# A change to a kernel

A Trainium2 kernel in raw Bass. Each change is traced through the code before it is run; then its result is given, and at the end why.

## The inputs

The reference program's inputs, by name, type and shape:

~~~text
x: float32 [256, 1024]
src: int32 [8192]
dst: int32 [8192]
L0_gnn_W_hh: float32 [2048, 1024]
L0_gnn_b_hh: float32 [1024]
L0_gnn_W_oo: float32 [2048, 1024]
L0_gnn_b_oo: float32 [1024]
L0_gnn_W_ho: float32 [2048, 1024]
L0_gnn_b_ho: float32 [1024]
L0_gnn_W_a: float32 [1024, 1]
L0_gnn_b_a: float32 [1]
L0_gnn_W_hn: float32 [2048, 1024]
L0_gnn_b_hn: float32 [1024]
L0_gnn_W_on: float32 [2048, 1024]
L0_gnn_b_on: float32 [1024]
L1_gnn_W: float32 [1024, 1024]
L1_gnn_a: float32 [1, 2048]
~~~

## The kernel

This version passes the check below. Parts that the changes do not touch are left out, as marked.

~~~python
from contextlib import ExitStack
import concourse.bass as bass
from concourse import mybir
P = 128
N = 256
D = 1024
E = 8192
NH = 64
E_HH, E_OO = 128, 640
E_ST = E_HH + E_OO
E_HO = E - E_ST
JH = E_HO // P
JS = JH // 2
JO = E_OO // P
Q = 64
NC = (N // Q) ** 2
U = 4
NT = -(-(JH + NC - 1) // U) * U
TURNS = NT // U
LAG = 6
KC = D // P
NS = 4
NB = 4
SLOPE, EPS_L1, EPS_LN = 0.1, 1e-5, 1e-5
BIG = 3.0e38
# ... lines 26 to 30 left out
ALU = mybir.AluOpType
ACT = mybir.ActivationFunctionType
AX = mybir.AxisListType.X
AXY = mybir.AxisListType.XY
def gnn_two_layers(nc, x, src, dst, W_hh, b_hh, W_oo, b_oo, W_ho, b_ho, W_a, b_a, W_hn, b_hn, W_on, b_on,
                   L1_W, L1_a, out):
    ctx = ExitStack()
    with ctx:
        def sb(name, shape, dt=F32, stack=ctx):
            return stack.enter_context(nc.sbuf_tensor(name, shape, dt))
        def sem(name):
            return ctx.enter_context(nc.semaphore(name))
        x_nat = sb("x_nat", [P, 2, D])
        xT_hi = sb("xT_hi", [P, KC, N], F32R)
        xT_lo = sb("xT_lo", [P, KC, N], F32R)
# ... lines 46 to 50 left out
        ident = sb("ident", [P, P])
# ... lines 52 to 60 left out
        keys = sb("keys", [P, NT, 3])
# ... lines 62 to 75 left out
        S_log = sb("S_log", [P, 3, 2, N])
        S_cnt = sb("S_cnt", [P, 3, 2, N])
        top = sb("top", [P, 2, 2])
# ... lines 79 to 81 left out
        Ao_tab = A_tab[:].rearrange("p (h k) d -> p h k d", h=2)
        Bo_tab = B_tab[:].rearrange("p (h k) d -> p h k d", h=2)
# ... lines 84 to 107 left out
        key_col = sb("key_col", [P, 2, NT], F32, sort)
        key_u8 = sb("key_u8", [NT, 2, P], U8, sort)
# ... lines 110 to 116 left out
        key_rows = sb("key_rows", [P, 2, NT * P], U8, regions)
        x_both = sb("x_both", [P, KC, 2, 2, Q], F32R, regions)
        regions.close()
        last = ExitStack()
        PT = sb("PT", [P, 2, N], F32, last)
        zT_hi = sb("zT_hi", [P, KC, N], F32R, last)
        zT_lo = sb("zT_lo", [P, KC, N], F32R, last)
        z_both = sb("z_both", [P, KC, 2, 2, Q], F32R, last)
# ... lines 125 to 130 left out
        soft = junk[:, 0, :].bitcast(F32)
        key_dram = nc.dram_tensor("key_rows_scratch", [2, NT, P], U8, kind="Internal").ap()
        ps = ctx.enter_context(nc.psum_tensor("ps", [P, 4096], F32))
        G0, G1 = ps[:, 0:2048], ps[:, 2048:4096]
        def flat(T, a=0, b=KC):
            return T[:, a:b, :].rearrange("p c n -> p (c n)")
        def bank(b):
            return ps[:, b * 512:(b + 1) * 512]
# ... lines 139 to 150 left out
        dve_done = sem("dve_done")
        setup_done = sem("setup_done")
        pe_step = sem("pe_step")
        act_step = sem("act_step")
        dve_step = sem("dve_step")
        placed = sem("placed")
        keys_out = sem("keys_out")
        keys_back = sem("keys_back")
# ... lines 159 to 168 left out
        scattered = sem("scattered")
        both_made = sem("both_made")
# ... lines 171 to 177 left out
        chunks = [(name, k + i) for name, _, k in stream for i in range(2)]
        turn = {key: n for n, key in enumerate(chunks)}
        END = {"hh": 16, "ooA": 24, "ooB": 32, "hoA": 40, "hoB": 48, "updx": 64, "upd": 80, "h1": 88}
        UX = END["hoB"] + 12
        def by_pool(n):
            return NB < n < END["hh"] and n % 3 == 2 or n >= END["hoB"] + NB and n % 4 == 3
        def lo_count(n, pool):
            return sum(by_pool(m) == pool for m in range(n + 1))
        PE_STAGES = ["xT", "ghT0", "ghT1", "totals", "perm0", "perm1", "keysT", "PT", "zT0", "zT1", "x1T", "albc", "hp"]
        ACT_STAGES = ["xT", "ghT0", "ghT1", "ooA_hi", "ooB_hi", "soft", "zT0", "zT1", "lows", "sd0", "x1T",
                      "h1_0", "h1_1", "lrelu", "elu", "sd1"]
        DVE_STAGES = ["tot", "xT", "ghT0", "ghT1", "slots", "tiles0", "steer", "D_hh", "ooA_b", "ooA_lo", "ooB_lo", "key0",
                      "tiles1", "D_oo", "keys", "key_u8", "hoA_b", "hoA_lo", "hoB_lo", "maxima", "P", "PT", "zT0",
                      "zT1", "var0", "x1", "x1T", "al", "lr", "ET", "hpn", "var1", "out"]
        def pe_at(s):
            return PE_STAGES.index(s) + 1
        def act_at(s):
            return ACT_STAGES.index(s) + 1
        def dve_at(s):
            return DVE_STAGES.index(s) + 1
        block = ctx.enter_context(nc.Block())
        @block.sync
        def _(sp):
            for k, v in enumerate((src, dst)):
                sp.dma_start(st_row[:, k, 0:E_HH], v[0:E_HH].partition_broadcast(P)).then_inc(hh_rows_in, 16)
            sp.dma_start(x_nat[:], x.rearrange("(h p) d -> p h d", p=P)).then_inc(x_in, 16)
            for n, (name, W, k) in enumerate(stream):
                if n >= NS:
                    last_of = 2 * (n - NS) + 1
                    sp.wait_ge(lo_made, lo_count(last_of, False))
                    if lo_count(last_of, True):
                        sp.wait_ge(lo_pool, lo_count(last_of, True))
                sp.dma_start(W_raw[:, n % NS, :, :], W[k * P:(k + 2) * P, :].rearrange("(i p) d -> p i d", p=P)) \
                  .then_inc(w_in[n % NS], 16)
            sp.wait_ge(dve_step, dve_at("out"))
            sp.dma_start(out.rearrange("(h p) d -> p h d", p=P), y2[:]).then_inc(out_in, 16)
            sp.wait_ge(out_in, 16)
        @block.gpsimd
        def _(pool):
            mine = [0]
            def link(ins):
                mine[0] += 1
                ins.then_inc(pool_done, 1)
                pool.wait_ge(pool_done, mine[0])
# ... lines 222 to 251 left out
            def oo_onehots(t):
                if t >= 3:
                    pool.wait_ge(gathered, t - 2)
                for k in range(2):
                    edges_of = st_row[:, k, E_HH:E_ST].rearrange("p (m t) -> p t m", t=JO)[:, t - 1, :]
                    for h in range(2):
                        ga.tensor_scalar(st_ohTr[:, t % 2, k, h, :], edges_of, pcol[:, 1 + h:2 + h], None,
                                         ALU.is_equal).then_inc(st_oh, 1)
# ... lines 260 to 272 left out
            def lows(a, b):
                for n in range(a, b):
                    if by_pool(n):
                        pool.wait_ge(hi_made, n + 1)
                        ga.tensor_tensor(W_lo[:, n % NB, :], W_raw[:, n // 2 % NS, n % 2, :],
                                         W_hi[:, n % NB, :].bitcast(F32), ALU.subtract).then_inc(lo_pool, 1)
# ... lines 279 to 287 left out
            def settle(n):
                ga.tensor_tensor(spare[0:1, n:n + 1], zero_b[0:1, 0:1], zero_b[0:1, 1:2], ALU.add)
            def ho_turn(i):
                first = isinstance(i, int)
                if not first:
                    pool.wait_ge(sc_made, 2 * U * i)
                pool.wait_ge(reduced, 1 + JO + U * (i + 1))
                if not first:
                    settle(0)
                ga.tensor_copy(keys_now[:], keys[:, 0:U, :] if first else keys[:, bass.ds(U * i, U), :])                   .then_inc(keys_staged, 1)
                pool.wait_ge(keys_staged, i + 1)
                for b in range(U):
                    if not first and b % 2 == 0:
                        pool.wait_ge(scattered, 1 + JO + U * (i - 1) + b + 2)
                        settle(1 + b)
                    ga.tensor_scalar(sc_r[:, b, 0, :], irow[:, 1:Q + 1], keys_now[:, b, 0:1],
                                     keys_now[:, b, 2:3], ALU.is_equal, ALU.mult).then_inc(sc_made, 1)
                    ga.tensor_scalar(sc_l[:, b, :], irow[:, 1:P + 1], keys_now[:, b, 1:2], None,
                                     ALU.is_equal).then_inc(sc_made, 1)
            def side_by_side(both, hi, lo, a, b):
                for q in range(2):
                    for i, part in enumerate((hi, lo) if q == 0 else (lo, hi)):
                        ins = ga.tensor_copy(both[:, a:b, q, i, :], part[:, a:b, q * Q:(q + 1) * Q])
                        if (q, i) != (1, 1):
                            link(ins)
                ins.then_inc(both_made, 1)
            pool.wait_ge(keys_out, 16)
            side_by_side(x_both, xT_hi, xT_lo, 0, KC)
            ho_turn(0)
            with pool.Fori(1, TURNS) as i:
                ho_turn(i)
            lows(END["hh"], UX)
            for s in range(2):
                pool.wait_ge(dve_step, dve_at(f"zT{s}"))
                side_by_side(z_both, zT_hi, zT_lo, 4 * s, 4 * s + 4)
                lows(UX + 2 * s, UX + 2 * s + 2)
            lows(UX + 4, len(chunks))
        @block.scalar
        def _(act):
            sa = nc.scalar
            for k, v in enumerate((src, dst)):
                act.dma_start(edges[:, k, :], v[E_ST:E].rearrange("(p j) -> p j", p=P)).then_inc(edges_in, 16)
            for k, v in enumerate((src, dst)):
                act.dma_start(st_row[:, k, E_HH:], v[E_HH:E_ST].partition_broadcast(P)).then_inc(st_rows_in, 16)
            for k, v in enumerate((src, dst)):
                act.dma_start(st_col[:, k, 0:1], v[0:E_HH].rearrange("(p j) -> p j", p=P)).then_inc(consts_in, 16)
                act.dma_start(st_col[:, k, 1:], v[E_HH:E_ST].rearrange("(p j) -> p j", p=P)).then_inc(consts_in, 16)
            act.dma_start(wa_bc[:], W_a.rearrange("d o -> (d o)").partition_broadcast(P)).then_inc(consts_in, 16)
            act.dma_start(ba_bc[:], b_a.partition_broadcast(P)).then_inc(consts_in, 16)
            act.dma_start(bias_bc[:, 0, :], b_hh.partition_broadcast(P)).then_inc(biases_in, 16)
            act.dma_start(bias_bc[:, 1, :], b_oo.partition_broadcast(P)).then_inc(biases_in, 16)
            def high(n):
                act.wait_ge(w_in[n // 2 % NS], 16 * (n // 2 // NS + 1))
                if n >= NB:
                    act.wait_ge(chunk_used, n - NB + 1)
                sa.copy(W_hi[:, n % NB, :], W_raw[:, n // 2 % NS, n % 2, :]).then_inc(hi_made, 1)
            def highs(a, b):
                for n in range(a + NB, min(b + NB, len(chunks))):
                    high(n)
            act.wait_ge(pe_step, pe_at("xT"))
            sa.copy(flat(xT_hi), G0).then_inc(act_step, 1)
            for n in range(NB):
                high(n)
            for k in range(2):
                act.wait_ge(pe_step, pe_at(f"ghT{k}"))
                sa.copy(hh_hi[:, k, :, :].rearrange("p c n -> p (c n)"), G1[:, k * D:(k + 1) * D]).then_inc(act_step, 1)
            highs(0, END["ooA"])
            act.wait_ge(dve_step, dve_at("ooA_b"))
            sa.copy(Ao_tab[:, :, 0, :], G1.rearrange("p (h d) -> p h d", h=2)).then_inc(act_step, 1)
            highs(END["ooA"], END["ooB"])
            act.wait_ge(chunk_used, END["ooB"])
            sa.copy(Bo_tab[:, :, 0, :], G0.rearrange("p (h d) -> p h d", h=2)).then_inc(act_step, 1)
            act.wait_ge(dve_step, dve_at("D_hh"))
            act.dma_start(bias_bc[:, 0, :], b_ho.partition_broadcast(P)).then_inc(biases_in, 16)
            highs(END["ooB"], END["hoA"])
            act.wait_ge(dve_step, dve_at("key_u8"))
            act.dma_start(key_dram.rearrange("k t m -> t k m"), key_u8[:]).then_inc(keys_out, 16)
            def table_high(tab, acc):
                for q in range(4):
                    r = (q % 2) * Q
                    sa.copy(tab[0:Q, q, :], acc[r:r + Q, (q // 2) * D:(q // 2 + 1) * D]).then_inc(quarter_hi, 1)
            act.wait_ge(dve_step, dve_at("hoA_b"))
            table_high(A_tab, G1)
            act.wait_ge(keys_out, 16)
            act.dma_start(key_rows[:].rearrange("p k n -> p (k n)"),
                          key_dram.rearrange("k t m -> (k t m)").partition_broadcast(P)).then_inc(keys_back, 16)
            for k in range(2):
                act.dma_start(bias_bc[:, k, :], L1_a[0, k * D:(k + 1) * D].partition_broadcast(P)) \
                   .then_inc(biases_in, 16)
            highs(END["hoA"], END["hoB"])
            act.wait_ge(chunk_used, END["hoB"])
            table_high(B_tab, G0)
            def distance(t, b):
                k = key_rows[:, :, t * P:(t + 1) * P] if isinstance(t, int) else key_rows[:, :, bass.ds(t * P, P)]
                sa.activation(oh_dist[:, b, :, :], k, ACT.Abs, bias=pcol[:, 3:4]).then_inc(dist_made, 1)
            def onehot(t, b):
                act.wait_ge(dist_made, t + 1)
                if not isinstance(t, int) or t >= 1:
                    act.wait_ge(oh_made, t)
                    act.wait_ge(gathered, JO + t - 1)
                sa.activation(oh[:, b, :, :], oh_dist[:, b, :, :], ACT.Relu, bias=1.0, scale=-1.0) \
                  .then_inc(oh_made, 1)
            act.wait_ge(keys_back, 16)
            distance(0, 0)
            onehot(0, 0)
            distance(1, 1)
            with act.Fori(1, NT // 2) as i:
                onehot(2 * i - 1, 1)
                distance(2 * i, 0)
                onehot(2 * i, 0)
                distance(2 * i + 1, 1)
            onehot(NT - 1, 1)
            act.wait_ge(gathered, JO + NT)
            act.dma_start(bn_bc[0:Q, 0, :], b_hn.partition_broadcast(Q)).then_inc(biases_in, 16)
            act.dma_start(bn_bc[Q:P, 0, :], b_on.partition_broadcast(Q)).then_inc(biases_in, 16)
            act.dma_start(bn_bc[:, 1, :], b_on.partition_broadcast(P)).then_inc(biases_in, 16)
            highs(END["hoB"], UX - NB)
            act.wait_ge(dve_step, dve_at("maxima"))
            for h in range(2):
                ins = sa.activation(S_log[:, :, h, :], S_log[:, :, h, :], ACT.Exp, bias=small[:, h:h + 1])
            ins.then_inc(act_step, 1)
            highs(UX - NB, UX)
            for s in range(2):
                act.wait_ge(pe_step, pe_at(f"zT{s}"))
                sa.copy(flat(zT_hi, 4 * s, 4 * s + 4), G0[:, 0:D]).then_inc(act_step, 1)
                highs(UX + 2 * s, UX + 2 * s + 2)
            highs(UX + 4, END["upd"])
            act.wait_ge(chunk_used, END["upd"])
            sa.copy(y2[0:Q, 0, :], G0[Q:P, D:2 * D])
            sa.copy(y2[Q:P, 0, :], G1[0:Q, 0:D]).then_inc(act_step, 1)
            act.wait_ge(dve_step, dve_at("var0"))
            sa.activation(small[:, 8:10], small[:, 4:6], ACT.Sqrt, bias=eps_ln[:, 0:1]).then_inc(act_step, 1)
            act.wait_ge(pe_step, pe_at("x1T"))
            sa.copy(flat(xT_hi), G0).then_inc(act_step, 1)
            highs(END["upd"], END["h1"])
            act.wait_ge(chunk_used, END["h1"])
            for h in range(2):
                sa.copy(h1[:, h, :], G1[:, h * D:(h + 1) * D]).then_inc(act_step, 1)
            act.wait_ge(dve_step, dve_at("lr"))
            sa.activation(PT[:], PT[:], ACT.Exp, scale=-1.0).then_inc(act_step, 1)
            act.wait_ge(dve_step, dve_at("hpn"))
            sa.activation(y2[:], y2[:], ACT.Exp).then_inc(act_step, 1)
            act.wait_ge(dve_step, dve_at("var1"))
            sa.activation(small[:, 8:10], small[:, 4:6], ACT.Sqrt, bias=eps_ln[:, 0:1]).then_inc(act_step, 1)
        @block.vector
        def _(dve):
            v = nc.vector
            mine = [0]
            def link(ins):
                mine[0] += 1
                ins.then_inc(dve_done, 1)
                dve.wait_ge(dve_done, mine[0])
            said = [0]
            def stage(name):
                assert DVE_STAGES[said[0]] == name, name
                said[0] += 1
                v.nop().then_inc(dve_step, 1)
            def low(n):
                if not by_pool(n):
                    dve.wait_ge(hi_made, n + 1)
                    v.tensor_tensor(W_lo[:, n % NB, :], W_raw[:, n // 2 % NS, n % 2, :],
                                    W_hi[:, n % NB, :].bitcast(F32), ALU.subtract).then_inc(lo_made, 1)
            def lows(a, b):
                for n in range(a, b):
                    low(n)
# ... lines 453 to 494 left out
            def tiles(s):
                link(v.tensor_tensor(tile_oh[:], slot_f[:, 0, s * JS:(s + 1) * JS].unsqueeze(2)
                                     .broadcast_to([P, JS, NT]), irow[:, 0:NT].unsqueeze(1)
                                     .broadcast_to([P, JS, NT]), ALU.is_equal))
                stage(f"tiles{s}")
            def places(s):
                link(v.tensor_tensor(pos_oh[:], slot_f[:, 1, s * JS:(s + 1) * JS].unsqueeze(2)
                                     .broadcast_to([P, JS, P]), irow[:, 0:P].unsqueeze(1)
                                     .broadcast_to([P, JS, P]), ALU.is_equal))
            def static_logit(t):
                if t == 0:
                    acc = G0[:, 0:D]
                    dve.wait_ge(chunk_used, END["hh"])
                    dve.wait_ge(biases_in, 32)
                    dve.wait_ge(consts_in, 96)
                    link(v.tensor_copy(st_colf[:], st_col[:]))
                    link(v.tensor_tensor(acc, acc, bias_bc[:, 0, :], ALU.add))
                else:
                    acc = G1[:, (t % 2) * D:(t % 2 + 1) * D]
                    dve.wait_ge(gathered, t)
                link(v.scalar_tensor_tensor(junk[:, 0, :], acc, 0.0, wa_bc[:], ALU.max, ALU.mult,
                                            accum_out=st_logit[:, t:t + 1]))
                v.nop().then_inc(reduced, 1)
            def split_logits(a, b):
                link(v.tensor_copy(part_b[:, 0, a:b], st_logit[:, a:b]))
                link(v.tensor_copy(part_f[:, 0, a:b], part_b[:, 0, a:b]))
                link(v.tensor_tensor(rest[:, a:b], st_logit[:, a:b], part_f[:, 0, a:b], ALU.subtract))
                link(v.tensor_copy(part_b[:, 1, a:b], rest[:, a:b]))
                link(v.tensor_copy(part_f[:, 1, a:b], part_b[:, 1, a:b]))
                link(v.tensor_tensor(part_f[:, 2, a:b], rest[:, a:b], part_f[:, 1, a:b], ALU.subtract))
            def static_operands(t):
                if t >= 1:
                    dve.wait_ge(scattered, t)
                v.tensor_scalar(st_scl[:], irow[:, 0:N], st_colf[:, 1, t:t + 1], None, ALU.is_equal)
                v.tensor_scalar(st_one[:], irow[:, 0:N], st_colf[:, 0, t:t + 1], None, ALU.is_equal)
                for r in range(3):
                    ins = v.tensor_scalar(st_scr[:, r, :], irow[:, 0:N], st_colf[:, 0, t:t + 1],
                                          part_f[:, r, t:t + 1], ALU.is_equal, ALU.mult)
                link(ins)
                v.nop().then_inc(st_made, 1)
            def take_sums(kind, logits, counts):
                C, L = (T[:, kind, :, :].rearrange("p h (q n) -> p (h q) n", q=counts.shape[1] // 2)
                        for T in (S_cnt, S_log))
                link(v.tensor_copy(C, counts))
                link(v.tensor_copy(L, logits))
            def mean_logits(kind):
                Cf, Lf = (T[:, kind, :, :].rearrange("p h n -> p (h n)") for T in (S_cnt, S_log))
                link(v.tensor_scalar(soft, Cf, 1.0, None, ALU.max))
                link(v.reciprocal(soft, soft))
                link(v.tensor_tensor(Lf, Lf, soft, ALU.mult))
                link(v.tensor_scalar(soft, Cf, 0.0, -BIG, ALU.is_equal, ALU.mult))
                link(v.scalar_tensor_tensor(Lf, Lf, ba_bc[:, 0:1], soft, ALU.add, ALU.add))
# ... lines 547 to 563 left out
            link(v.memset(steer[:], 0))
            for c in range(2):
                link(v.tensor_scalar(steer[0:1, 0:NT, c], tcls_i[0:1, 1 + c, :], float(D), None, ALU.mult))
            link(v.tensor_scalar(steer[0:1, LAG:, 2], tcls_i[0:1, 0, :], float(2 * Q), None, ALU.mult))
            link(v.tensor_scalar(tcls[:, 1, :], tcls_i[:, 3, :], float(Q), None, ALU.mult))
            stage("steer")
            lows(END["hh"] + NB + 4, END["ooA"] + NB)
            def add_bias(acc, k):
                for h in range(2):
                    link(v.tensor_tensor(acc[:, h * D:(h + 1) * D], acc[:, h * D:(h + 1) * D], bias_bc[:, k, :],
                                         ALU.add))
            def low_half(tab, acc):
                for h in range(2):
                    link(v.tensor_tensor(tab[:, h, 1, :], acc[:, h * D:(h + 1) * D],
                                         tab[:, h, 0, :].bitcast(F32), ALU.subtract))
            def low_quarter(tab, acc, before):
                for q in range(4):
                    r = (q % 2) * Q
                    dve.wait_ge(quarter_hi, before + q + 1)
                    link(v.tensor_tensor(tab[Q:P, q, :], acc[r:r + Q, (q // 2) * D:(q // 2 + 1) * D],
                                         tab[0:Q, q, :].bitcast(F32), ALU.subtract))
            dve.wait_ge(scattered, 1)
            take_sums(0, *(bank(b).rearrange("p (h n) -> p h n", h=2) for b in (2, 3)))
            stage("D_hh")
            dve.wait_ge(chunk_used, END["ooA"])
            add_bias(G1, 1)
            stage("ooA_b")
            low(END["ooA"] + NB)
            mean_logits(0)
            dve.wait_ge(act_step, act_at("ooA_hi"))
            low_half(Ao_tab, G1)
            stage("ooA_lo")
            lows(END["ooA"] + NB + 1, END["ooB"] + NB)
            dve.wait_ge(act_step, act_at("ooB_hi"))
            low_half(Bo_tab, G0)
            stage("ooB_lo")
            dve.wait_ge(pe_step, pe_at("perm0"))
            link(v.tensor_copy(key_col[:].rearrange("p k t -> p (k t)"), bank(4)[:, 0:2 * NT]))
            stage("key0")
            for t in range(1, 1 + JO):
                static_logit(t)
            split_logits(1, 1 + JO)
            places(1)
            tiles(1)
            for t in range(1, 1 + JO):
                low(END["ooB"] + NB + t - 1)
                static_operands(t)
            lows(END["ooB"] + NB + JO, END["hoA"] + NB)
            dve.wait_ge(scattered, 1 + JO)
            take_sums(1, *(bank(b).rearrange("p (h n) -> p h n", h=2) for b in (0, 1)))
            stage("D_oo")
            mean_logits(1)
            for h in range(2):
                link(v.tensor_reduce(top[:, 0, h:h + 1], S_log[:, 0:2, h, :], AXY, ALU.max))
            dve.wait_ge(pe_step, pe_at("perm1"))
            link(v.tensor_tensor(key_col[:].rearrange("p k t -> p (k t)"), key_col[:].rearrange("p k t -> p (k t)"),
                                 bank(3)[:, 0:2 * NT], ALU.add))
            link(v.tensor_copy(keys[:, :, 0], key_col[:, 0, :]))
            link(v.tensor_tensor(keys[:, :, 1], key_col[:, 1, :], tcls[:, 1, :], ALU.add))
            stage("keys")
            dve.wait_ge(pe_step, pe_at("keysT"))
            link(v.tensor_copy(key_u8[:].rearrange("t k m -> t (k m)"), bank(2)[0:NT, 0:2 * P]))
            stage("key_u8")
            dve.wait_ge(biases_in, 48)
            dve.wait_ge(chunk_used, END["hoA"])
            add_bias(G1, 0)
            stage("hoA_b")
            low(END["hoA"] + NB)
            low_quarter(A_tab, G1, 0)
            stage("hoA_lo")
            lows(END["hoA"] + NB + 1, END["hoB"] + NB)
            low_quarter(B_tab, G0, 4)
            stage("hoB_lo")
            def reduce_tile(t, b):
                acc = G1[:, (b % 2) * D:(b % 2 + 1) * D]
                dve.wait_ge(gathered, JO + 1 + t)
                v.scalar_tensor_tensor(junk[:, b % 2, :], acc, 0.0, wa_bc[:], ALU.max, ALU.mult,
                                       accum_out=keys[:, t:t + 1, 2] if isinstance(t, int) else
                                       keys[:, bass.ds(t, 1), 2]).then_inc(reduced, 1)
            def ones_tile(t, b, peeled):
                if not peeled or t >= U:
                    dve.wait_ge(scattered, 1 + JO + t - U + 1)
                v.tensor_scalar(sc_r[:, b, 1, :], irow[:, 1:Q + 1], keys[:, t:t + 1, 0] if peeled else
                                keys[:, bass.ds(t, 1), 0], None, ALU.is_equal).then_inc(ones_made, 1)
            for t in range(2 * U):
                reduce_tile(t, t % U)
                if t >= U:
                    ones_tile(t - U, t % U, True)
            with dve.Fori(2, TURNS) as i:
                for b in range(U):
                    reduce_tile(U * i + b, b)
                    ones_tile(U * i + b - U, b, False)
            for t in range(NT - U, NT):
                ones_tile(t, t % U, True)
            dve.wait_ge(reduced, 1 + JO + NT)
            lows(END["hoB"] + NB, END["hoB"] + NB + 3)
            dve.wait_ge(scattered, 1 + JO + NT)
            take_sums(2, *(G0[:, 0:D].rearrange("p (g r n) -> p r g n", r=2, n=Q)[:, r, :, :] for r in range(2)))
            mean_logits(2)
# ... lines 663 to 667 left out
            lows(END["hoB"] + NB + 6, UX)
            dve.wait_ge(act_step, act_at("soft"))
            Lf, Cf = S_log[:].rearrange("p k h n -> p (k h n)"), S_cnt[:].rearrange("p k h n -> p (k h n)")
            link(v.tensor_tensor(Lf, Lf, Cf, ALU.mult))
# ... lines 672 to 680 left out
            lows(UX, UX + NB)
            dve.wait_ge(pe_step, pe_at("PT"))
            link(v.tensor_copy(PT[:].rearrange("p h n -> p (h n)"), bank(0)))
            stage("PT")
            for s in range(2):
                dve.wait_ge(act_step, act_at(f"zT{s}"))
                own = (4 * s, 4 * s + 4)
                link(v.tensor_tensor(flat(zT_lo, *own), G0[:, 0:D], flat(zT_hi, *own).bitcast(F32), ALU.subtract))
                stage(f"zT{s}")
                lows(UX + NB + 2 * s, UX + NB + 2 * s + 2)
            lows(UX + NB + 4, END["upd"] + NB)
            link(v.tensor_tensor(S_cnt[:, 0, :, :], S_cnt[:, 0, :, :], S_cnt[:, 1, :, :], ALU.add))
            link(v.tensor_tensor(S_cnt[:, 0, :, :], S_cnt[:, 0, :, :], S_cnt[:, 2, :, :], ALU.add))
            def statistics(res, h):
                for g in range(2):
                    link(v.bn_stats(small[:, 16 + 12 * h + 6 * g:22 + 12 * h + 6 * g],
                                    res[:, h, g * 512:(g + 1) * 512]))
                link(v.bn_aggr(small[:, 40 + 2 * h:42 + 2 * h], small[:, 16 + 12 * h:28 + 12 * h]))
                link(v.tensor_copy(small[:, 4 + h:5 + h], small[:, 41 + 2 * h:42 + 2 * h]))
            def normalise(res, dest, deviation):
                dve.wait_ge(act_step, act_at(deviation))
                link(v.reciprocal(small[:, 10:12], small[:, 8:10]))
                for h in range(2):
                    link(v.tensor_scalar(dest[:, h, :], res[:, h, :], small[:, 40 + 2 * h:41 + 2 * h],
                                         small[:, 10 + h:11 + h], ALU.subtract, ALU.mult))
# ... lines 706 to 759 left out
        def _(pe):
            mm = nc.tensor.matmul
            said = [0]
            def stage(ins, name):
                assert PE_STAGES[said[0]] == name, name
                said[0] += 1
                ins.then_inc(pe_step, 1)
            def split_chunk(n):
                pe.wait_ge(lo_pool if by_pool(n) else lo_made, lo_count(n, by_pool(n)))
                return W_hi[:, n % NB, :], W_lo[:, n % NB, :]
            def dense(a, b, acc, hi, lo, blocks, first, end):
                for n in range(a, b):
                    W1, W0 = split_chunk(n)
                    for m in range(blocks):
                        for x_part, W_parts in ((hi, (W1, W0)), (lo, (W1,))):
                            for f in range(0, D, 512):
                                for W in W_parts:
                                    ins = mm(acc[:, m * D + f:m * D + f + 512], x_part(n - first, m), W[:, f:f + 512],
                                             start=(n == first and x_part is hi and W is W1),
                                             stop=(n == end - 1 and x_part is lo))
                    ins.then_inc(chunk_used, 1)
            def x_dense(a, b, acc, first=None, end=None):
                dense(a, b, acc, lambda c, m: xT_hi[:, c, m * P:(m + 1) * P],
                      lambda c, m: xT_lo[:, c, m * P:(m + 1) * P], 2, a if first is None else first,
                      b if end is None else end)
            def open_bank(b):
                mm(bank(b), zero_b[0:1, 0:P], zero_b[0:1, :], start=True, stop=False, skip_group_check=True)
# ... lines 787 to 807 left out
            def scatter_static(t):
                logits, counts = (bank(2), bank(3)) if t == 0 else (bank(0), bank(1))
                pe.wait_ge(st_made, t + 1)
                for h in range(2):
                    for r in range(3):
                        mm(logits[:, h * N:(h + 1) * N], st_scl[:, h * P:(h + 1) * P], st_scr[:, r, :],
                           start=(t <= 1 and h == 0 and r == 0), stop=(t in (0, JO) and r == 2), skip_group_check=True)
                    ins = mm(counts[:, h * N:(h + 1) * N], st_scl[:, h * P:(h + 1) * P], st_one[:],
                             start=(t <= 1 and h == 0), stop=t in (0, JO), skip_group_check=True)
                ins.then_inc(scattered, 1)
# ... lines 818 to 823 left out
            def perm(s, dest):
                pe.wait_ge(placed, s + 1)
                for j in range(JS):
                    ins = mm(dest[:, 0:2 * NT], pos_oh[:, j, :], tile_val[:, j, :, :].rearrange("p k t -> p (k t)"),
                             start=(j == 0), stop=(j == JS - 1))
                stage(ins, f"perm{s}")
# ... lines 830 to 832 left out
            for t in range(1, JO + 1):
# ... lines 834 to 844 left out
                ins.then_inc(gathered, 1)
            pe.wait_ge(reduced, 1 + JO)
            for n in range(END["ooB"], END["hoA"]):
                x_dense(n, n + 1, G1, END["ooB"], END["hoA"])
                t = n - END["ooB"] - 1
                if 1 <= t <= JO:
                    scatter_static(t)
            perm(1, bank(3))
            pe.wait_ge(dve_step, dve_at("keys"))
            for k in range(2):
                ins = nc.tensor.transpose(bank(2)[0:NT, k * P:(k + 1) * P], key_col[:, k, :], ident[:])
            stage(ins, "keysT")
            pe.wait_ge(dve_step, dve_at("key_u8"))
            x_dense(END["hoA"], END["hoB"], G0)
            pe.wait_ge(dve_step, dve_at("hoB_lo"))
            open_bank(0)
            open_bank(1)
            def load(t):
                row = steer[0:1, t, :] if isinstance(t, int) else                     steer[0:1, bass.ds(t, 1), :].rearrange("p t c -> p (t c)")
                return nc.values_load_multi_w_load_instructions(
                    row, engines=(mybir.EngineType.PE,), min_val=0, max_val=3 * D,
                    skip_runtime_bounds_check_because="columns by their making")[1]
            def gather(t, b, sq, dq):
                pe.wait_ge(oh_made, t + 1)
                if not isinstance(t, int):
                    pe.wait_ge(reduced, 1 + JO + t - 1)
                elif t >= 2:
                    pe.wait_ge(reduced, 1 + JO + t - 1)
                for k, (tab, q) in enumerate(((A_tab, sq), (B_tab, dq))):
                    for n in range(2):
                        ins = mm(G1[:, (b % 2) * D + n * 512:(b % 2) * D + (n + 1) * 512], oh[:, b % 2, k, :],
                                 tab[:].rearrange("p q d -> p (q d)")[:, n * 512:][:, bass.ds(q, 512)],
                                 start=(k == 0), stop=(k == 1))
                ins.then_inc(gathered, 1)
            def scatter(t, b, column):
                pe.wait_ge(ones_made, t + 1)
                pe.wait_ge(sc_made, 2 * (t + 1))
                ins = mm(G0[:, bass.ds(column.with_bounds(min_val=0, max_val=14 * Q), 2 * Q)], sc_l[:, b, :], sc_r[:, b, :, :].rearrange("p r n -> p (r n)"),
                         start=False, stop=False, skip_group_check=True)
                ins.then_inc(scattered, 1)
            def ho_turn(i):
                for b in range(U):
                    of_source, of_target, column = load(U * i + b)
                    gather(U * i + b, b, of_source, of_target)
                    if not isinstance(i, int) or U * i + b >= LAG:
                        scatter(U * i + b - LAG, (b - LAG) % U, column)
# ... lines 891 to 898 left out
            def update(a, b):
                for n in range(a, b):
                    name, k = chunks[n]
                    (hi, lo, both), c = ((xT_hi, xT_lo, x_both), (zT_hi, zT_lo, z_both))[k // KC], k % KC
                    W1, W0 = split_chunk(n)
                    first, final = k == 0, k == 2 * KC - 1
                    if n == END["hoB"] + 2:
                        pe.wait_ge(reduced, 1 + JO + NT)
                    q = 0 if name == "hn" else 1
                    acc = ps[:, (2 + 2 * q) * 512:(4 + 2 * q) * 512]
                    for f in range(0, D, 512):
                        for W in (W1, W0):
                            ins = mm(acc[:, f:f + 512], both[:, c, q, :, :].rearrange("p k n -> p (k n)"), W[:, f:f + 512], start=first and W is W1,
                                     stop=final and W is W0)
                    if q == 1:
                        for part, Ws in ((hi, (W1, W0)), (lo, (W1,))):
                            for f in range(0, D, 512):
                                for W in Ws:
                                    ins = mm(G1[:, D + f:D + f + 512], part[:, c, P:N], W[:, f:f + 512],
                                             start=first and part is hi and W is W1, stop=final and part is lo)
                    ins.then_inc(chunk_used, 1)
            pe.wait_ge(both_made, 1)
            update(END["hoB"], UX)
            pe.wait_ge(dve_step, dve_at("P"))
            for hs in range(2):
                for hd in range(2):
                    ins = nc.tensor.transpose(bank(0)[:, hs * N + hd * P:hs * N + (hd + 1) * P],
                                              S_log[:, 0, hd, hs * P:(hs + 1) * P], ident[:])
            stage(ins, "PT")
            pe.wait_ge(dve_step, dve_at("PT"))
            for s in range(2):
                if s == 1:
                    pe.wait_ge(dve_step, dve_at("zT0"))
                for c in range(4):
                    for hs in range(2):
                        d = 4 * s + c
                        ins = mm(G0[:, c * N:(c + 1) * N], x_nat[:, hs, d * P:(d + 1) * P], PT[:, hs, :],
                                 start=(hs == 0), stop=(hs == 1))
                stage(ins, f"zT{s}")
                update(UX + 2 * s, UX + 2 * s + 2)
            assert UX + 4 == END["updx"]
            pe.wait_ge(both_made, 3)
            update(END["updx"], END["upd"])
            pe.wait_ge(dve_step, dve_at("x1"))
            for c in range(KC):
                for h in range(2):
                    ins = nc.tensor.transpose(G0[:, c * N + h * P:c * N + (h + 1) * P], x1[:, h, c * P:(c + 1) * P],
                                              ident[:])
            stage(ins, "x1T")
            pe.wait_ge(dve_step, dve_at("x1T"))
            x_dense(END["upd"], END["h1"], G1)
            pe.wait_ge(dve_step, dve_at("al"))
# ... lines 951 to 962 left out
_INS = ['x', 'src', 'dst', 'L0_gnn_W_hh', 'L0_gnn_b_hh', 'L0_gnn_W_oo', 'L0_gnn_b_oo', 'L0_gnn_W_ho', 'L0_gnn_b_ho',
        'L0_gnn_W_a', 'L0_gnn_b_a', 'L0_gnn_W_hn', 'L0_gnn_b_hn', 'L0_gnn_W_on', 'L0_gnn_b_on', 'L1_gnn_W', 'L1_gnn_a']
def kernel(**inputs):
# ... lines 966 to 971 left out
    for name in _INS:
        a = _np.ascontiguousarray(inputs[name])
        arrays[f"in_{name}_dram"] = a
        args.append(nc.dram_tensor(f"in_{name}_dram", a.shape, _mybir.dt.from_np(a.dtype), kind="ExternalInput").ap())
    args.append(nc.dram_tensor("out_0_dram", (N, D), F32, kind="ExternalOutput").ap())
# ... lines 977 to 980 left out
~~~

## The check

Each version is built for the chip and then run in the instruction-level simulator with its race detector on. The run must end, and the outputs must be finite and agree with the reference within bounds. A version can fail by a data race, a semaphore race, a deadlock, NaN or inf, wrong values, a read of memory that it has not written, or a refusal by the build. The simulator fills memory that was never written with NaN and refuses most reads of bytes that still belong to an earlier tile.

## Change 1, to the kernel above

~~~diff
--- before.py
+++ after.py
@@ -184,10 +184,10 @@
         def lo_count(n, pool):
             return sum(by_pool(m) == pool for m in range(n + 1))
         PE_STAGES = ["xT", "ghT0", "ghT1", "totals", "perm0", "perm1", "keysT", "PT", "zT0", "zT1", "x1T", "albc", "hp"]
-        ACT_STAGES = ["xT", "ghT0", "ghT1", "ooA_hi", "ooB_hi", "soft", "zT0", "zT1", "lows", "sd0", "x1T",
+        ACT_STAGES = ["xT", "ghT0", "ghT1", "ooA_hi", "ooB_hi0", "ooB_hi1", "soft", "zT0", "both0", "zT1", "both1", "lows", "sd0", "x1T",
                       "h1_0", "h1_1", "lrelu", "elu", "sd1"]
         DVE_STAGES = ["tot", "xT", "ghT0", "ghT1", "slots", "tiles0", "steer", "D_hh", "ooA_b", "ooA_lo", "ooB_lo", "key0",
-                      "tiles1", "D_oo", "keys", "key_u8", "hoA_b", "hoA_lo", "hoB_lo", "maxima", "P", "PT", "zT0",
+                      "tiles1", "D_oo", "keys", "hoA_b", "hoA_lo", "key_u8", "hoB_lo", "maxima", "P", "PT", "zT0",
                       "zT1", "var0", "x1", "x1T", "al", "lr", "ET", "hpn", "var1", "out"]
         def pe_at(s):
             return PE_STAGES.index(s) + 1
@@ -304,24 +304,18 @@
                                      keys_now[:, b, 2:3], ALU.is_equal, ALU.mult).then_inc(sc_made, 1)
                     ga.tensor_scalar(sc_l[:, b, :], irow[:, 1:P + 1], keys_now[:, b, 1:2], None,
                                      ALU.is_equal).then_inc(sc_made, 1)
-            def side_by_side(both, hi, lo, a, b):
-                for q in range(2):
-                    for i, part in enumerate((hi, lo) if q == 0 else (lo, hi)):
-                        ins = ga.tensor_copy(both[:, a:b, q, i, :], part[:, a:b, q * Q:(q + 1) * Q])
-                        if (q, i) != (1, 1):
-                            link(ins)
-                ins.then_inc(both_made, 1)
+            pool.wait_ge(dve_step, dve_at("key_u8"))
+            pool.dma_start(key_dram.rearrange("k t m -> t k m"), key_u8[:]).then_inc(keys_out, 16)
             pool.wait_ge(keys_out, 16)
-            side_by_side(x_both, xT_hi, xT_lo, 0, KC)
+            pool.dma_start(key_rows[:].rearrange("p k n -> p (k n)"),
+                           key_dram.rearrange("k t m -> (k t m)").partition_broadcast(P)).then_inc(keys_back, 16)
+            for q in range(2):
+                for i, part in enumerate((xT_hi, xT_lo) if q == 0 else (xT_lo, xT_hi)):
+                    ga.tensor_copy(x_both[:, :, q, i, :], part[:, :, q * Q:(q + 1) * Q]).then_inc(both_made, 1)
             ho_turn(0)
             with pool.Fori(1, TURNS) as i:
                 ho_turn(i)
-            lows(END["hh"], UX)
-            for s in range(2):
-                pool.wait_ge(dve_step, dve_at(f"zT{s}"))
-                side_by_side(z_both, zT_hi, zT_lo, 4 * s, 4 * s + 4)
-                lows(UX + 2 * s, UX + 2 * s + 2)
-            lows(UX + 4, len(chunks))
+            lows(END["hh"], len(chunks))
         @block.scalar
         def _(act):
             sa = nc.scalar
@@ -354,27 +348,23 @@
             highs(0, END["ooA"])
             act.wait_ge(dve_step, dve_at("ooA_b"))
             sa.copy(Ao_tab[:, :, 0, :], G1.rearrange("p (h d) -> p h d", h=2)).then_inc(act_step, 1)
-            highs(END["ooA"], END["ooB"])
+            highs(END["ooA"], END["ooB"] - 1)
             act.wait_ge(chunk_used, END["ooB"])
-            sa.copy(Bo_tab[:, :, 0, :], G0.rearrange("p (h d) -> p h d", h=2)).then_inc(act_step, 1)
+            for h in range(2):
+                sa.copy(Bo_tab[:, h, 0, :], G0[:, h * D:(h + 1) * D]).then_inc(act_step, 1)
             act.wait_ge(dve_step, dve_at("D_hh"))
             act.dma_start(bias_bc[:, 0, :], b_ho.partition_broadcast(P)).then_inc(biases_in, 16)
-            highs(END["ooB"], END["hoA"])
-            act.wait_ge(dve_step, dve_at("key_u8"))
-            act.dma_start(key_dram.rearrange("k t m -> t k m"), key_u8[:]).then_inc(keys_out, 16)
+            highs(END["ooB"] - 1, END["hoA"])
             def table_high(tab, acc):
                 for q in range(4):
                     r = (q % 2) * Q
                     sa.copy(tab[0:Q, q, :], acc[r:r + Q, (q // 2) * D:(q // 2 + 1) * D]).then_inc(quarter_hi, 1)
             act.wait_ge(dve_step, dve_at("hoA_b"))
             table_high(A_tab, G1)
-            act.wait_ge(keys_out, 16)
-            act.dma_start(key_rows[:].rearrange("p k n -> p (k n)"),
-                          key_dram.rearrange("k t m -> (k t m)").partition_broadcast(P)).then_inc(keys_back, 16)
             for k in range(2):
                 act.dma_start(bias_bc[:, k, :], L1_a[0, k * D:(k + 1) * D].partition_broadcast(P)) \
                    .then_inc(biases_in, 16)
-            highs(END["hoA"], END["hoB"])
+            highs(END["hoA"], END["hoB"] - 1)
             act.wait_ge(chunk_used, END["hoB"])
             table_high(B_tab, G0)
             def distance(t, b):
@@ -391,6 +381,7 @@
             distance(0, 0)
             onehot(0, 0)
             distance(1, 1)
+            high(END["hoB"] + NB - 1)
             with act.Fori(1, NT // 2) as i:
                 onehot(2 * i - 1, 1)
                 distance(2 * i, 0)
@@ -410,6 +401,10 @@
             for s in range(2):
                 act.wait_ge(pe_step, pe_at(f"zT{s}"))
                 sa.copy(flat(zT_hi, 4 * s, 4 * s + 4), G0[:, 0:D]).then_inc(act_step, 1)
+                for q in range(2):
+                    ins = sa.copy(z_both[:, 4 * s:4 * s + 4, q, q, :],
+                                  G0[:, 0:D].rearrange("p (c n) -> p c n", n=N)[:, :, q * Q:(q + 1) * Q])
+                ins.then_inc(act_step, 1)
                 highs(UX + 2 * s, UX + 2 * s + 2)
             highs(UX + 4, END["upd"])
             act.wait_ge(chunk_used, END["upd"])
@@ -567,44 +562,48 @@
             link(v.tensor_scalar(steer[0:1, LAG:, 2], tcls_i[0:1, 0, :], float(2 * Q), None, ALU.mult))
             link(v.tensor_scalar(tcls[:, 1, :], tcls_i[:, 3, :], float(Q), None, ALU.mult))
             stage("steer")
-            lows(END["hh"] + NB + 4, END["ooA"] + NB)
+            lows(END["hh"] + NB + 4, END["hh"] + NB + 6)
+            dve.wait_ge(scattered, 1)
+            take_sums(0, *(bank(b).rearrange("p (h n) -> p h n", h=2) for b in (2, 3)))
+            stage("D_hh")
+            lows(END["hh"] + NB + 6, END["ooA"] + NB)
             def add_bias(acc, k):
                 for h in range(2):
                     link(v.tensor_tensor(acc[:, h * D:(h + 1) * D], acc[:, h * D:(h + 1) * D], bias_bc[:, k, :],
                                          ALU.add))
-            def low_half(tab, acc):
-                for h in range(2):
-                    link(v.tensor_tensor(tab[:, h, 1, :], acc[:, h * D:(h + 1) * D],
-                                         tab[:, h, 0, :].bitcast(F32), ALU.subtract))
+            def low_half(tab, acc, h):
+                link(v.tensor_tensor(tab[:, h, 1, :], acc[:, h * D:(h + 1) * D],
+                                     tab[:, h, 0, :].bitcast(F32), ALU.subtract))
             def low_quarter(tab, acc, before):
                 for q in range(4):
                     r = (q % 2) * Q
                     dve.wait_ge(quarter_hi, before + q + 1)
                     link(v.tensor_tensor(tab[Q:P, q, :], acc[r:r + Q, (q // 2) * D:(q // 2 + 1) * D],
                                          tab[0:Q, q, :].bitcast(F32), ALU.subtract))
-            dve.wait_ge(scattered, 1)
-            take_sums(0, *(bank(b).rearrange("p (h n) -> p h n", h=2) for b in (2, 3)))
-            stage("D_hh")
             dve.wait_ge(chunk_used, END["ooA"])
             add_bias(G1, 1)
             stage("ooA_b")
             low(END["ooA"] + NB)
             mean_logits(0)
             dve.wait_ge(act_step, act_at("ooA_hi"))
-            low_half(Ao_tab, G1)
+            for h in range(2):
+                low_half(Ao_tab, G1, h)
             stage("ooA_lo")
-            lows(END["ooA"] + NB + 1, END["ooB"] + NB)
-            dve.wait_ge(act_step, act_at("ooB_hi"))
-            low_half(Bo_tab, G0)
+            lows(END["ooA"] + NB + 1, END["ooB"] + NB - 1)
+            for h in range(2):
+                dve.wait_ge(act_step, act_at(f"ooB_hi{h}"))
+                low_half(Bo_tab, G0, h)
             stage("ooB_lo")
+            low(END["ooB"] + NB - 1)
             dve.wait_ge(pe_step, pe_at("perm0"))
             link(v.tensor_copy(key_col[:].rearrange("p k t -> p (k t)"), bank(4)[:, 0:2 * NT]))
             stage("key0")
-            for t in range(1, 1 + JO):
+            places(1)
+            static_logit(1)
+            tiles(1)
+            for t in range(2, 1 + JO):
                 static_logit(t)
             split_logits(1, 1 + JO)
-            places(1)
-            tiles(1)
             for t in range(1, 1 + JO):
                 low(END["ooB"] + NB + t - 1)
                 static_operands(t)
@@ -612,18 +611,12 @@
             dve.wait_ge(scattered, 1 + JO)
             take_sums(1, *(bank(b).rearrange("p (h n) -> p h n", h=2) for b in (0, 1)))
             stage("D_oo")
-            mean_logits(1)
-            for h in range(2):
-                link(v.tensor_reduce(top[:, 0, h:h + 1], S_log[:, 0:2, h, :], AXY, ALU.max))
             dve.wait_ge(pe_step, pe_at("perm1"))
             link(v.tensor_tensor(key_col[:].rearrange("p k t -> p (k t)"), key_col[:].rearrange("p k t -> p (k t)"),
                                  bank(3)[:, 0:2 * NT], ALU.add))
             link(v.tensor_copy(keys[:, :, 0], key_col[:, 0, :]))
             link(v.tensor_tensor(keys[:, :, 1], key_col[:, 1, :], tcls[:, 1, :], ALU.add))
             stage("keys")
-            dve.wait_ge(pe_step, pe_at("keysT"))
-            link(v.tensor_copy(key_u8[:].rearrange("t k m -> t (k m)"), bank(2)[0:NT, 0:2 * P]))
-            stage("key_u8")
             dve.wait_ge(biases_in, 48)
             dve.wait_ge(chunk_used, END["hoA"])
             add_bias(G1, 0)
@@ -631,7 +624,15 @@
             low(END["hoA"] + NB)
             low_quarter(A_tab, G1, 0)
             stage("hoA_lo")
-            lows(END["hoA"] + NB + 1, END["hoB"] + NB)
+            lows(END["hoA"] + NB + 1, END["hoA"] + NB + 3)
+            dve.wait_ge(pe_step, pe_at("keysT"))
+            link(v.tensor_copy(key_u8[:].rearrange("t k m -> t (k m)"), bank(4)[0:NT, 0:2 * P]))
+            stage("key_u8")
+            mean_logits(1)
+            low(END["hoA"] + NB + 3)
+            for h in range(2):
+                link(v.tensor_reduce(top[:, 0, h:h + 1], S_log[:, 0:2, h, :], AXY, ALU.max))
+            lows(END["hoA"] + NB + 4, END["hoB"] + NB - 1)
             low_quarter(B_tab, G0, 4)
             stage("hoB_lo")
             def reduce_tile(t, b):
@@ -649,6 +650,7 @@
                 reduce_tile(t, t % U)
                 if t >= U:
                     ones_tile(t - U, t % U, True)
+            low(END["hoB"] + NB - 1)
             with dve.Fori(2, TURNS) as i:
                 for b in range(U):
                     reduce_tile(U * i + b, b)
@@ -686,6 +688,10 @@
                 dve.wait_ge(act_step, act_at(f"zT{s}"))
                 own = (4 * s, 4 * s + 4)
                 link(v.tensor_tensor(flat(zT_lo, *own), G0[:, 0:D], flat(zT_hi, *own).bitcast(F32), ALU.subtract))
+                for q in range(2):
+                    of = (slice(None), slice(*own), slice(q * Q, (q + 1) * Q))
+                    link(v.tensor_copy(z_both[:, slice(*own), q, 1 - q, :], zT_lo[of]))
+                dve.wait_ge(act_step, act_at(f"both{s}"))
                 stage(f"zT{s}")
                 lows(UX + NB + 2 * s, UX + NB + 2 * s + 2)
             lows(UX + NB + 4, END["upd"] + NB)
@@ -851,11 +857,12 @@
                     scatter_static(t)
             perm(1, bank(3))
             pe.wait_ge(dve_step, dve_at("keys"))
+            x_dense(END["hoA"], END["hoA"] + 3, G0, END["hoA"], END["hoB"])
+            pe.wait_ge(dve_step, dve_at("hoA_lo"))
             for k in range(2):
-                ins = nc.tensor.transpose(bank(2)[0:NT, k * P:(k + 1) * P], key_col[:, k, :], ident[:])
+                ins = nc.tensor.transpose(bank(4)[0:NT, k * P:(k + 1) * P], key_col[:, k, :], ident[:])
             stage(ins, "keysT")
-            pe.wait_ge(dve_step, dve_at("key_u8"))
-            x_dense(END["hoA"], END["hoB"], G0)
+            x_dense(END["hoA"] + 3, END["hoB"], G0, END["hoA"], END["hoB"])
             pe.wait_ge(dve_step, dve_at("hoB_lo"))
             open_bank(0)
             open_bank(1)
@@ -917,7 +924,7 @@
                                     ins = mm(G1[:, D + f:D + f + 512], part[:, c, P:N], W[:, f:f + 512],
                                              start=first and part is hi and W is W1, stop=final and part is lo)
                     ins.then_inc(chunk_used, 1)
-            pe.wait_ge(both_made, 1)
+            pe.wait_ge(both_made, 4)
             update(END["hoB"], UX)
             pe.wait_ge(dve_step, dve_at("P"))
             for hs in range(2):
@@ -937,7 +944,7 @@
                 stage(ins, f"zT{s}")
                 update(UX + 2 * s, UX + 2 * s + 2)
             assert UX + 4 == END["updx"]
-            pe.wait_ge(both_made, 3)
+            pe.wait_ge(dve_step, dve_at("zT1"))
             update(END["updx"], END["upd"])
             pe.wait_ge(dve_step, dve_at("x1"))
             for c in range(KC):
~~~

### Trace

1. The diff, hunk by hunk.
- Stage lists: ACT gains `ooB_hi0/1`, `both0`, `both1`. In the DVE list, `key_u8` moves behind `hoA_lo`.
- Pool: issues both key DMAs (`keys_out`, `keys_back`). `x_both` becomes four copies, each incrementing `both_made`. The `z_both` copies go, and the lows are merged.
- ACT: `Bo_tab` high in two halves, chunks 35 and 51 delayed, key DMAs removed, two `z_both` copies from G0 per s.
- DVE: `D_hh` earlier, chunk 35 and 51 lows later, `places(1)`/`tiles(1)` earlier, `mean_logits(1)` later, `key_u8` read from bank 4, `z_both` low copies, a wait on `both{s}`.
- PE: chunks 40..42 before the key transposes, which go to bank 4. `both_made` waits become 4 and `zT1`.

2. Constants: JH=58, NT=76, TURNS=19, JO=5, UX=60. G0 is banks 0-3 and G1 is banks 4-7. Pool lows are 5, 8, 11, 14, then 55, 59, 63 and so on. Printed ACT increments follow the new list: ooA_hi, ooB_hi0, ooB_hi1, soft, zT0, both0, zT1, both1. The DVE code says keys, hoA_b, hoA_lo, key_u8, hoB_lo, so the assertion in `stage` holds.

3. Can the earlier `dve.wait_ge(scattered, 1)` hang? DVE has made lows below 24, then 24 and 25. `scatter_static(0)` itself needs `st_made` 1. Its place on PE is left out (partly left out: kernel, PE lines 787-823), but ooB fills G0, which holds banks 2 and 3, so the sums must be scattered and read before chunk 24. Everything PE needs below chunk 24 is already made. No cycle appears.

4. ooB. `highs(24, 31)` makes 28..34. ACT waits `chunk_used` 32, which needs lows to 31, and DVE makes 29..34 before it waits on `ooB_hi0`. ACT half 0 reads banks 0-1 and half 1 reads banks 2-3. DVE half 0 may run beside ACT half 1, on other banks. `highs(31, 40)` then makes 35..43, and DVE's `low(35)` comes after `ooB_lo`. ACT also waits on `D_hh`, already said. It closes.

5. `places(1)` and `tiles(1)`. DVE has waited on `perm0`, so PE has finished with `pos_oh`, and perm0 waited on `placed`, so `tile_oh` half 0 was consumed. `tiles1` now needs only gathered 1 in place of gathered 5, a weaker demand, so Pool gains no new cycle. `key0` still reads bank 4 before `static_logit(1)`.

6. The reordered ho start. PE issues `x_dense(40, 43, G0, 40, 48)`. Lows 36..40 come from the loop and 41..43 from `lows(41, 44)`, all before `keys`. G0 banks 0, 1 and 3 were read before `keys`, so overwriting is ordered. `first` and `end` stay 40 and 48, so only chunk 40 starts the banks.
- DVE after `hoA_b` does `low(44)`: ACT runs `table_high(A_tab, G1)` and then `high(44)`, which needs `chunk_used` 41. Chunk 40 gives it.
- `lows(45, 47)` needs highs 45 and 46, thus `chunk_used` 42 and 43. Chunks 41 and 42 give these before PE stops at `hoA_lo`.
- `hoA_lo` comes before those lows, so PE does the transposes and DVE reaches `keysT`.
- `low(47)` needs `chunk_used` 44, from chunk 43, behind keysT. Low 43 is made.
- `lows(48, 51)` needs 45..47. Chunk 47 has its low.
SP loads pair 25 after low 43. No cycle.

7. Bank 4 for keysT: is anything still reading G1? `hoA_lo` follows four `quarter_hi` waits and four linked subtractions, so both readers are done. The output is [76, 256] fp32, 1024 bytes, inside one bank. The next G1 write is `gather(0)`, behind `oh_made`, `keys_back` and `key_u8`. Ordered.

8. Chunk 51. ACT makes it after `distance(1, 1)`. It needs `chunk_used` 48, already waited for, and pair 25. DVE's `low(51)` sits after `reduce_tile(7)`. Tiles 1..7 need ACT's loop, which follows `high(51)` without needing low 51. PE first needs low 51 in `update`, after the ho turns. `lo_made` keeps chunk order, since 52 follows.

9. Key DMAs on Pool. `pool.wait_ge(dve_step, dve_at("key_u8"))` precedes the write, `keys_out` 16 precedes the read of `key_dram`, and ACT waits `keys_back` 16. The Trainium skill page on DMA says the full 16 means the data landed. Neither DMA transposes or touches PSUM, so GpSimd may issue them. `key_rows` may reuse memory freed from `sort`. The printed users of that stage, among them perm1, keysT, the key copies and the first key DMA, finish before `key_rows` is written. `mean_logits(1)`, now later, uses S_log, S_cnt and `junk`; `junk` is written in the tile loop while `key_rows` is live, so they cannot share bytes. The full layout is left out (partly left out: kernel, lines 84-116).

10. `x_both`: four copies to disjoint (q, i) planes, each +1, and PE waits for 4. Every increment is required, so no subset can meet the wait. The (0: hi, lo; 1: lo, hi) order is kept.

11. `z_both`. ACT writes [q, q], the high part, and DVE writes [q, 1-q], the low part: the same layout as `side_by_side`. Shapes are [P, 4, 64] on both sides. The DVE copy reads `zT_lo` after a linked subtraction. The second ACT copy carries the increment; the Trainium skill page on PSUM calls the ScalarE queue strict FIFO. The `soft` stage signals two exps by its last one in the same way.

12. Can PE overwrite G0 for s=1 too soon? PE waits on `zT0`, and DVE issues that stage only after `both0`. For `update(64, 80)` PE waits on `zT1`, which covers both planes of both halves. Does `z_both` overwrite memory PE still reads? ACT starts after `pe_at("zT0")`, as the old Pool copy did through `dve zT0`, so PE's progress is bounded no worse. Pool's earlier writes are ordered through `both_made` and `scattered`.

13. Do two engines meet in a bank? DVE waits for `act_at("zT{s}")`, then reads `G0[:, 0:D]`, banks 0-1 on all partitions. ACT, past that same increment, reads the same banks for `z_both`. Nothing orders these two. Both are reads, so no bytes can differ by order. The Trainium skill page on PSUM nevertheless says that a ScalarE read against a VectorE read of one bank and quadrant collides on hardware. Whether the simulator's check counts read against read cannot be settled from these lines. The other overlaps, such as step 4 (new here) and `table_high` against `low_quarter`, use other banks or partition halves, so the passing code gives no answer.

14. Pool's merged lows: 55 waits `hi_made` 56, then 59, 63 and so on. ACT's highs no longer depend on Pool beyond that, and Pool waits for no zT stage. `lo_pool` order is unchanged. ACT's `highs(60, 62)` follows `both0`; DVE's `lows(64, 66)` follows the zT0 stage. No cycle.

15. Weighing. Values, counts and wait cycles close. The riskiest new access is the extra G0 read on ACT: against PE's rewrite it is closed by `dve.wait_ge(act_step, act_at(f"both{s}"))`, and against DVE's read it is an unordered pair of reads, which a detector of conflicting accesses would not normally count. The likelier forecast is a pass, with a bank conflict at zT as the first failure otherwise.

Verdict before the run: it passes the check (chance of passing: 66 in 100).

### Result

The version failed with a data race.

~~~text
PsumBankConflict: PSUM bank conflict (core 0): DVE READ(ps) and the earlier Activation READ(ps) both use PSUM bank 0, partitions 0-31, and nothing orders them: the earlier instruction is Activation instruction #253 and engine DVE is only synchronized with Activation instructions through #251.
Prior Instruction I-629 : ACT TensorCopy out=[dt.float32r@z_both_set+192:[[2048, 128], [256, 4], [1, 64]]] in=[dt.float32@ps_set+64:[[4096, 128], [256, 4], [1, 64]]]  update:S[act_step]++1
Current Instruction I-1318 : DVE TensorTensor wait:S[act_step]>=8 out=[dt.float32r@zT_lo_set:[[2048, 128], [1, 1024]]] in=[dt.float32@ps_set:[[4096, 128], [1, 1024]], dt.float32@zT_hi_set:[[2048, 128], [1, 1024]]] op=AluOpType.subtract  update:S[dve_done]++1
~~~

## Trying a fix

Step 13 found it: DVE I-1318 subtracts from `G0[:, 0:D]` after `act_step` 8, which is `zT0`, while ACT I-629 (#253) reads bank 0 for `z_both` and signals `both0`, 9. DVE must wait for `both{s}` before subtracting.

~~~diff
--- before.py
+++ after.py
@@ -686,5 +686,5 @@
             stage("PT")
             for s in range(2):
-                dve.wait_ge(act_step, act_at(f"zT{s}"))
+                dve.wait_ge(act_step, act_at(f"both{s}"))
                 own = (4 * s, 4 * s + 4)
                 link(v.tensor_tensor(flat(zT_lo, *own), G0[:, 0:D], flat(zT_hi, *own).bitcast(F32), ALU.subtract))
@@ -692,5 +692,4 @@
                     of = (slice(None), slice(*own), slice(q * Q, (q + 1) * Q))
                     link(v.tensor_copy(z_both[:, slice(*own), q, 1 - q, :], zT_lo[of]))
-                dve.wait_ge(act_step, act_at(f"both{s}"))
                 stage(f"zT{s}")
                 lows(UX + NB + 2 * s, UX + NB + 2 * s + 2)
~~~

Both `z_both` copies precede the `both{s}` increment on ACT, so DVE's first read of banks 0-1 now follows all three ACT reads, for each s. ACT waits on nothing between `zT{s}` and `both{s}`, so no wait cycle is added, and the stage still covers both planes for PE. The remaining risk is a later fault that the stop hid, such as memory under `z_both`, whose placement rests partly on lines left out. Chance of passing: 88 in 100.

The patched version passed the check.

The run confirms that the bank conflict is gone and that nothing behind it fails the check; the patched version was not run on a chip. The patch cures the fault: the subtraction now follows every ACT read of G0 for that s. It gives up the overlap of DVE's subtraction with ACT's two `z_both` copies. The copies stay split between ACT and DVE, as the change intended.

## Why change 1 failed

The rule that decides is in the message and on the Trainium skill page on PSUM: unordered accesses by two engines to one bank and quadrant conflict, reads against reads included. Before the change, ACT read G0 once per s here, in the copy that carries the zT increment, so DVE's wait covered it. A chip would be harmed when the reads overlap: the page reports `PSUM_COLLISION` and mostly wrong data for colliding readers.

The trace in hindsight. Step 13 reached the pair: "ACT, past that same increment, reads the same banks for `z_both`. Nothing orders these two." It then played it down. It assumed that "no bytes can differ by order", although the Trainium skill page it cites says that colliding reads mostly return wrong data. It also left open whether the check counts read against read; the message shows that it does.

Step 15 went further, to "would not normally count", with no support. It rightly called the access closed by `both{s}` against PE's rewrite. In the failing version that wait stood after the DVE subtraction and did nothing for it; the patched version moves it in front.

The printed code showed the missing order before the run. Steps 11 and 12 hold on the layout of `z_both` and on PE's rewrite of G0.

To carry over. When a change adds a PSUM read behind a stage increment, check which other engine that increment releases into the same bank. On trn2 two unordered reads by ScalarE and VectorE of one bank and quadrant are already a fault.
